# A change to a kernel

A Trainium2 kernel in raw Bass. Each change is traced through the code before it is run; then its result is given, and at the end why.

## The inputs

From the reference program:

~~~python
kernel_name = 'mk_seq_postln_d2_jaxref_r8_b4c302'
~~~

The reference program's inputs, by name, type and shape:

~~~text
L0_attn_x: float32 [2, 512, 512]
L0_attn_Wqkv: float32 [512, 384]
L0_attn_bqkv: float32 [384]
L0_attn_Wo: float32 [128, 512]
L0_attn_bo: float32 [512]
L0_ffn_ln_w: float32 [512]
L0_ffn_gate_w: float32 [1792, 512]
L0_ffn_up_w: float32 [1792, 512]
L0_ffn_down_w: float32 [512, 1792]
L1_attn_w_qkv: float32 [768, 512]
L1_attn_b_qkv: float32 [768]
L1_attn_w_o: float32 [512, 512]
L1_attn_b_o: float32 [512]
L1_ffn_gate_w: float32 [513, 3]
L1_ffn_gate_b: float32 [3]
L1_ffn_w1: float32 [3, 512, 512]
L1_ffn_b1: float32 [3, 512]
L1_ffn_w2: float32 [3, 512, 512]
L1_ffn_b2: float32 [3, 512]
~~~

## The kernel

This version passes the check below. Parts that the changes do not touch are left out, as marked.

~~~python
from contextlib import ExitStack
import numpy as np
import concourse.bass as bass
from concourse import mybir
from concourse.alu_op_type import AluOpType as ALU
ACT = mybir.ActivationFunctionType
F32 = mybir.dt.float32
F32R = mybir.dt.float32r
BF16 = mybir.dt.bfloat16
F16 = mybir.dt.float16
AX = mybir.AxisListType
P = 128
B = 2
S = 512
H = 512
T = S // P
HT = H // P
D0 = H // 4
F = 1792
NI = F // P
# ... lines 21 to 26 stand in the diff
VW = 3 * HD + 1
QK = (NH + NKV) * HD
QKV1 = QK + NKV * HD
# ... lines 30 to 32 left out
SCALE1 = float(HD) ** -0.5
SHIFT1 = 14 * float(np.log(2.0))
MASKED = -1e30
RING = 4
CHUNK = 3 * H
# ... lines 38 to 43 stand in the diff
    for b in range(B):
        chunks += [("w_ffn", i, 3 * H) for i in range(NI)]
    for b in range(B):
        chunks += [("w_qkv1", i, CHUNK) for i in range(2)] + [("w_o1", i, 2 * H) for i in range(2)]
    for b in range(B):
        chunks += [("w_moe", i, 2 * H) for i in range(E * FE)]
    return chunks
def post_ln_layers(nc, dram):
# ... lines 52 to 56 left out
    with ctx:
# ... lines 58 to 69 left out
        def region(base, items):
            out = []
            for name, shape, dt in items:
                out.append(at(name, shape, dt, base))
                base += size(shape, dt)
            assert base <= limit, (items[-1][0], base, limit)
            return out, base
        def sem(name):
            return ctx.enter_context(nc.semaphore(name))
        xs = [sb(f"xs{b}", [P, T, H], F32) for b in range(B)]
        XTh = sb("XTh", [P, HT, S], F32R)
        XTl = sb("XTl", [P, HT, S], F32R)
        ident = sb("ident", [P, P], F32)
        identb = sb("identb", [P, P], BF16)
        maskb = sb("maskb", [P, P], BF16)
        maskT = sb("maskT", [P, P], BF16)
# ... lines 86 to 111 left out
        fwh, f_end = region(f_end, [(f"fwh{i}", [P, 3 * H], F32R) for i in range(WSLOTS)])
        fwl, f_end = region(f_end, [(f"fwl{i}", [P, 3 * H], F32R) for i in range(WSLOTS)])
# ... lines 114 to 118 left out
        (Ph0, Ph1, Pl0, Pl1), p_end = region(base, [
            ("Ph0", [P, PW], F16), ("Ph1", [P, PW], F16), ("Pl0", [P, PW], F16), ("Pl1", [P, PW], F16)])
        Ph, Pl = [Ph0, Ph1], [Pl0, Pl1]
        (w1h, w1l, qkv0, qkv1, rot0, rot1, t2), end = region(base, [
            ("w1h", [P, HT, QKV1], F32R), ("w1l", [P, HT, QKV1], F32R), ("qkv0", [P, QKV1], F32),
            ("qkv1", [P, QKV1], F32), ("rot0", [P, QK], F32), ("rot1", [P, QK], F32), ("t2", [P, QK], F32)])
        qkv, rot = [qkv0, qkv1], [rot0, rot1]
        assert end <= p_end
        Pf, pf_end = region(p_end, [(f"Pf{i}", [P, 1024], F32) for i in range(3)])
# ... lines 128 to 138 stand in the diff
        mwh, m_end = region(base, [(f"mwh{i}", [P, 2 * H], F32R) for i in range(WSLOTS)])
        mwl, m_end = region(m_end, [(f"mwl{i}", [P, 2 * H], F32R) for i in range(WSLOTS)])
        (gwr, gwh, gwl, lgT, lg, asum, awt, asum2, rat, gb, wsum), m_end = region(m_end, [
            ("gwr", [P, HT, P], F32), ("gwh", [P, HT, P], F32R), ("gwl", [P, HT, P], F32R), ("lgT", [P, S], F32),
            ("lg", [P, T, E], F32), ("asum", [P, T], F32), ("awt", [P, 2, T], F32), ("asum2", [P, 2], F32),
            ("rat", [P, 2], F32), ("gb", [P, 2, E], F32), ("wsum", [P, 2, T], F32)])
        g, m_end = region(m_end, [(f"g{i}", [P, T, E], F32) for i in range(17)])
        assert m_end <= p_end
        ea, m_end = region(p_end, [(f"ea{i}", [P, S], F32) for i in range(2)])
        eah, m_end = region(m_end, [(f"eah{i}", [P, S], F32R) for i in range(2)])
        eal, m_end = region(m_end, [(f"eal{i}", [P, S], F32R) for i in range(2)])
        assert m_end <= pf_end
        (b2b, zacc), m_end = region(pf_end + PAIRS * S * 4, [("b2b", [P, E, H], F32), ("zacc", [P, T, H], F32)])
        assert m_end <= pf_end + (PAIRS + NKV) * S * 4
        ps = ctx.enter_context(nc.psum_tensor("ps", [P, 8, 512], F32))
        A0BANKS = ((4, 7, 0), (0, 3, 4))
        A1BANKS = ((0, 4), (4, 0))
# ... lines 156 to 161 stand in the diff
        s_wlo = sem("weights_lo")
        s_yread = sem("y_read")
        s_tp = sem("transposed")
# ... lines 165 to 172 left out
        s_lnout = sem("ln_out")
# ... lines 174 to 180 left out
        s_fhi, s_flo, s_fdn = sem("f_h_hi"), sem("f_h_lo"), sem("f_down")
        s_init = sem("a1_operands_init")
        s_q, s_qe = sem("a1_qkv_full"), sem("a1_qkv_read")
        s_rot, s_qhi, s_qlo, s_v = sem("a1_rotated"), sem("a1_qk_hi"), sem("a1_qk_lo"), sem("a1_v_parts")
        s_tq, s_eq, s_ek = sem("a1_qk_transposed"), sem("a1_q_operand"), sem("a1_k_operand")
        s_s1, s_mx = sem("a1_scores_for_max"), sem("a1_max")
        s_mt, s_mth, s_mtl, s_md = sem("a1_maxT"), sem("a1_maxT_hi"), sem("a1_maxT_lo"), sem("a1_max_rows")
        s_s2, s_p, s_ph, s_pl = sem("a1_scores"), sem("a1_probs"), sem("a1_p_hi"), sem("a1_p_lo")
        s_o, s_oe = sem("a1_out"), sem("a1_out_read")
        s_cos, s_xb = sem("a1_x_cos"), sem("a1_residual_bias")
        s_gw, s_lgT, s_lgTe, s_lg, s_as, s_rt, s_rk, s_rkb, s_w = (
            sem("m_gate_w"), sem("m_logitsT"), sem("m_logitsT_read"), sem("m_logits"), sem("m_abs"), sem("m_ratio"),
            sem("m_rank"), sem("m_rank_bc"), sem("m_weights"))
# ... lines 194 to 197 left out
        s_out = sem("out_written")
        N_CONST_DMA = 2
        def f32(ap):
            return ap.bitcast(F32)
        def rope(ap):
# ... lines 203 to 216 stand in the diff
        def _(sp):
            sp.dma_start(smallc[:], dram["smallc"]).then_inc(s_const_dma, 16)
            def load(n):
                name, i, cols = chunks[n]
                if n >= RING:
                    sp.wait_ge(s_wlo, n - RING + 1)
                src = dram[name] if i is None else dram[name][i]
                sp.dma_start(raw[n % RING][:, 0:cols], src).then_inc(s_raw[n % RING], 16)
            load(0)
# ... lines 226 to 232 stand in the diff
                    for dst, name, bc in ((cosb, "cosb", False), (sinb, "sinb", False), (bq1, "bq1", True),
                                          (bo1, "bo1", True)):
                        src = dram[name].partition_broadcast(P) if bc else dram[name]
                        sp.dma_start(dst[:], src).then_inc(s_a1d, 16)
# ... lines 237 to 243 left out
            for b in range(B):
                for _ in range(2):
                    load(n)
                    n += 1
# ... lines 248 to 260 stand in the diff
            sp.dma_start(b2b[:], dram["b2"].partition_broadcast(P)).then_inc(s_gwd, 16)
            sp.dma_start(gb[:], dram["gb"].partition_broadcast(P)).then_inc(s_gwd, 16)
            while n < len(chunks):
# ... lines 264 to 272 stand in the diff
            nc.gpsimd.memset(shift[:], SHIFT1)
            nc.gpsimd.memset(onesf[:], 1.0).then_inc(s_const, 1)
            nc.gpsimd.memset(ident[:], 0.0).then_inc(s_pchain, 1)
            nc.gpsimd.memset(row0[:], 0.0).then_inc(s_pchain, 1)
            nc.gpsimd.memset(maskb[:], 0.0).then_inc(s_pchain, 1)
            nc.gpsimd.memset(maskT[:], 0.0).then_inc(s_pchain, 1)
            pool.wait_ge(s_pchain, 2)
            nc.gpsimd.affine_select(out=ident[:], in_=ident[:], compare_op=ALU.not_equal, fill=1.0, base=0,
# ... lines 281 to 289 left out
            for b in range(B):
                if b == 0:
                    pool.wait_ge(s_fdn, NI * B)
                    nc.gpsimd.memset(f32(Kop[:]), 0.0)
                    nc.gpsimd.memset(Vs[:, :, :, VW - 1:VW], 1.0).then_inc(s_init, 1)
                if b:
                    pool.wait_ge(s_o, 2 * NKV * b)
                    pool.wait_ge(s_pl, 6 * NKV * b)
                    pool.wait_ge(s_tp, 4 * (TPP["O1", b - 1] + 1))
# ... lines 299 to 304 left out
                for t in range(T):
# ... lines 306 to 311 left out
                    nc.gpsimd.tensor_tensor(rope(rot[t % 2][:]), rope(x[:, 0:QK]), table(cosb, t),
                                            ALU.mult).then_inc(s_cos, 1)
                    v = x[:, QK:].rearrange("p (g d) -> p g d", d=HD)
                    r3 = vr[:].rearrange("p (g d) -> p g d", d=HD)
                    part = lambda k: Vs[:, t, :, k * HD:(k + 1) * HD]
                    for k, (op, src) in enumerate(((None, v), ((v, 0), r3), (None, r3), ((r3, 1), part(2)))):
                        if k:
                            pool.wait_ge(s_v, 4 * bt + k)
                        if op is None:
                            nc.gpsimd.tensor_copy(part(k // 2), src).then_inc(s_v, 1)
                        else:
                            nc.gpsimd.tensor_tensor(src, op[0], part(op[1]), ALU.subtract).then_inc(s_v, 1)
                pool.wait_ge(s_tplo, 4 * (TP["A1", b] + 1))
                pool.wait_ge(s_a1d, 64)
                nc.gpsimd.tensor_tensor(xs[b][:], xs[b][:], bo1[:, None, :].to_broadcast([P, T, H]),
                                        ALU.add).then_inc(s_xb, 1)
                for gg in range(NKV):
                    for u in range(6):
                        n_u = (b * NKV + gg) * 6 + u
                        cols = UW[u]
                        slot = Pf[n_u % 3]
                        pool.wait_ge(s_p, n_u + 1)
                        gi = b * NKV + gg
                        if gi >= 2:
                            pool.wait_ge(s_o, 2 * (gi - 1))
# ... lines 337 to 340 left out
        def _(act):
            def evac(out, in_, sm, func=ACT.Identity, **kw):
                return nc.scalar.activation(out, in_, func, **kw).then_inc(sm, 1)
            def tp_hi(key, scale=None):
                for h in range(HT):
                    act.wait_ge(s_tp, 4 * TPP[key] + h + 1)
                    kw = {} if scale is None else {"scale": scale[:, h:h + 1]}
                    dst = OTh1 if key[0] == "O1" else XTh
                    evac(dst[:, h, :], ps[:, TPB[key] + h, :], s_tphi, **kw)
            def ln_std(key):
                act.wait_ge(s_var, LN[key] + 1)
                nc.scalar.activation(std[:], mv[:, :, 1], ACT.Sqrt, bias=eps[:]).then_inc(s_std, 1)
            def split_hi(n, out):
                cols = chunks[n][2]
# ... lines 355 to 360 stand in the diff
            def rms(b):
                act.wait_ge(s_lnout, 4 * (LN["A0", b] + 1))
                if b:
                    act.wait_ge(s_tp, 4 * b)
                for t in range(T):
                    last = nc.scalar.activation(nx[:, t, :], xs[b][:, t, :], ACT.Square, accum_out=ss[:, t:t + 1])
                last.then_inc(s_achain, 1)
# ... lines 368 to 374 stand in the diff
                    evac(XTh[:, h, :], xT[:, h, :], s_tphi)
            x_hi(0)
            split_hi(1, wo0h[:])
            for b in range(B):
                q0, v0, o0 = A0BANKS[b]
                for k, out in enumerate((QTh, KTh, vT)):
                    act.wait_ge(s_a0qkv, 3 * b + k + 1)
# ... lines 382 to 387 stand in the diff
                    act.wait_ge(s_a0nm, T * b + q + 1)
                    nc.scalar.activation(P0[:, q, :], ps[:, o0 + q, :], ACT.Exp, bias=nm0[:, q:q + 1], scale=SCALE0,
                                         accum_out=sum0[:, q:q + 1]).then_inc(s_a0p, 1)
                for k in range(T):
                    act.wait_ge(s_a0pt, T * b + k + 1)
                    evac(PTh[:, k, :], ps[:, q0 + k, :], s_a0pthi)
                if b + 1 < B:
                    x_hi(b + 1)
                act.wait_ge(s_a0ot, b + 1)
# ... lines 397 to 404 stand in the diff
                if b == 0:
                    ln_std(("A0", 1))
                for i in range(NI):
                    gi = b * NI + i
                    n += 1
                    if gi + 1 < B * NI:
# ... lines 411 to 420 left out
                    evac(hhi[gi % 2][:], hh[gi % 2][:], s_fhi)
                    if b == 0 and i == 4:
# ... lines 423 to 434 stand in the diff
                        u = 5 * (b * T + t) + k
                        act.wait_ge(s_tq, u + 1)
                        evac(Qop[:, 4 * k:4 * k + 4, t * P:(t + 1) * P],
                             ps[:, ob + u % 4, :].rearrange("p (a q) -> p a q", a=4), s_eq)
                ob = A1BANKS[b][1]
                for t in range(T):
# ... lines 441 to 444 left out
                    r = rot[t % 2][:, 0:NH * HD].rearrange("p (h d) -> p h d", d=HD)
                    o = Qs[t % 2][:].rearrange("p h (k d) -> p h k d", d=HD)
                    for k in (0, 2):
                        nc.scalar.activation(o[:, :, k, :], r, ACT.Identity)
                    r = rot[t % 2][:, NH * HD:].rearrange("p (h d) -> p h d", d=HD)
                    o = (Ks0, Ks1)[t % 2][:].rearrange("p h (k d) -> p h k d", d=HD)
                    nc.scalar.activation(o[:, :, 0, :], r, ACT.Identity)
                    nc.scalar.activation(o[:, :, 1, :], r, ACT.Identity).then_inc(s_qhi, 1)
# ... lines 453 to 460 stand in the diff
                        act.wait_ge(s_s2, n_u + 1)
                        if n_u >= 3:
                            act.wait_ge(s_pl, n_u - 2)
                        banks = 1 if u == 5 else 2
                        r0 = 2 * (n_u % 3)
                        src = ps[:, r0:r0 + banks, 0:UW[u] // banks]
                        nc.scalar.activation(Pf[n_u % 3][:, 0:UW[u]].rearrange("p (a n) -> p a n", a=banks), src,
                                             ACT.Exp, bias=shift[:], scale=SCALE1).then_inc(s_p, 1)
# ... lines 469 to 476 stand in the diff
            for b in range(B):
                if b == 0:
                    act.wait_ge(s_gwd, 64)
# ... lines 480 to 486 stand in the diff
                    if gi + 1 < B * E * FE:
                        if gi + 1 >= WSLOTS:
                            act.wait_ge(s_e2, gi - WSLOTS + 2)
                        split_hi(n, mwh[(gi + 1) % WSLOTS][:])
# ... lines 491 to 510 left out
        def _(dve):
            steps = [0]
            def step(ins):
                steps[0] += 1
                ins.then_inc(s_chain, 1)
                dve.wait_ge(s_chain, steps[0])
            def sub(out, a, hi, sm):
                return nc.vector.tensor_tensor(out, a, f32(hi), ALU.subtract).then_inc(sm, 1)
            def split_lo(n, out, hi):
                cols = chunks[n][2]
                dve.wait_ge(s_whi, n + 1)
                sub(out, raw[n % RING][:, 0:cols], hi, s_wlo)
            def tp_lo(key, scale=None):
                n = TP[key]
                for h in range(HT):
                    dve.wait_ge(s_tphi, 4 * n + h + 1)
                    bank = TPB[key] + h
                    if scale is None:
                        hi, lo = (OTh1, OTl1) if key[0] == "O1" else (XTh, XTl)
                        sub(lo[:, h, :], ps[:, bank, :], hi[:, h, :], s_tplo)
                    else:
                        nc.vector.scalar_tensor_tensor(XTl[:, h, :], ps[:, bank, :], scale[:, h:h + 1],
                                                       f32(XTh[:, h, :]), ALU.mult, ALU.subtract).then_inc(s_tplo, 1)
# ... lines 534 to 540 left out
            def ln_apply(key, z, out):
                dve.wait_ge(s_var, LN[key] + 1)
                dve.wait_ge(s_std, LN[key] + 1)
                step(nc.vector.reciprocal(rstd[:], std[:]))
                for t in range(T):
                    nc.vector.tensor_scalar(out[:, t, :], z[:, t, :], mv[:, t, 0:1], rstd[:, t:t + 1], ALU.subtract,
                                            ALU.mult).then_inc(s_lnout, 1)
                dve.wait_ge(s_lnout, 4 * (LN[key] + 1))
            def add_y(key, bank, x, ready=None):
# ... lines 550 to 554 left out
                dve.wait_ge(s_yread, LN[key] + 1)
            def normed_rms(b):
                dve.wait_ge(s_fss, b + 1)
                step(nc.vector.reciprocal(ss[:], rr[:]))
                for t in range(T):
                    nc.vector.tensor_scalar(nx[:, t, :], xs[b][:, t, :], ss[:, t:t + 1], None,
                                            ALU.mult).then_inc(s_fnx, 1)
            flat = lambda t: t[:].rearrange("p a n -> p (a n)")
            split_lo(0, flat(w0l), flat(w0h))
# ... lines 564 to 570 stand in the diff
            x_lo(0)
            split_lo(1, wo0l[:], wo0h[:])
# ... lines 573 to 578 stand in the diff
                    nc.vector.scalar_tensor_tensor(lo[:], ps[:, q0 + k, :], smallc[:, BQ + k:BQ + k + 1], f32(hi[:]),
                                                   ALU.add, ALU.subtract).then_inc(s_a0lo, 1)
                dve.wait_ge(s_a0vhi, b + 1)
                sub(flat(Vl0), ps[:, v0, :], flat(Vh0), s_a0vlo)
                for q in range(T):
                    dve.wait_ge(s_a0s, T * b + q + 1)
                    step(nc.vector.reduce_max(mx0[:, q:q + 1], ps[:, o0 + q, :], AX.X))
                    nc.vector.tensor_scalar(nm0[:, q:q + 1], mx0[:, q:q + 1], -SCALE0, None,
# ... lines 587 to 592 stand in the diff
                if b + 1 < B:
                    x_lo(b + 1)
# ... lines 595 to 601 stand in the diff
                for t in range(T):
                    dve.wait_ge(s_y, 4 * Y["A0", b] + t + 1)
                    last = nc.vector.scalar_tensor_tensor(xs[b][:, t, :], ps[:, q0 + t, :], rs0[:, t:t + 1],
                                                          xb0[:, t, :], ALU.mult, ALU.add)
                last.then_inc(s_yread, 1)
                dve.wait_ge(s_yread, b + 1)
                ln_stats(("A0", b), xs[b])
# ... lines 609 to 611 left out
            for b in range(B):
                if b:
                    tp_lo(("F0", b), smallc[:, LNW:LNW + HT])
                for i in range(NI):
# ... lines 616 to 621 left out
                    nc.vector.tensor_tensor(hh[gi % 2][:], sg[gi % 2][:], ps[:, 6 + gi % 2, :],
                                            ALU.mult).then_inc(s_fh, 1)
                    dve.wait_ge(s_fhi, gi + 1)
                    sub(hlo[gi % 2][:], hh[gi % 2][:], hhi[gi % 2][:], s_flo)
                    if b == 0 and i == 1:
                        ln_apply(("A0", 1), xs[1], xs[1])
                    if b == 0 and i == 5:
                        normed_rms(1)
                    if b == 1 and i == 0:
                        add_y(("F0", 0), 0, xs[0])
                    if b == 1 and i == 1:
# ... lines 633 to 645 stand in the diff
                    dve.wait_ge(s_fdn, NI * B)
                    add_y(last_key, 0, last_x)
# ... lines 648 to 650 left out
                def k_operands(t):
                    u = 5 * (b * T + t) + 4
                    dve.wait_ge(s_tq, u + 1)
                    src = ps[:, ob + u % 4, :].rearrange("p (a q) -> p a q", a=4)
# ... lines 655 to 658 left out
                for t in range(T):
                    bt = b * T + t
                    dve.wait_ge(s_q, bt + 1)
                    if t >= 2:
                        dve.wait_ge(s_v, 4 * (bt - 1))
                    x, r = qkv[t % 2], rot[t % 2]
                    nc.vector.tensor_tensor(x[:], ps[:, pb + 2 * (t % 2):pb + 2 * (t % 2) + 2, :].rearrange(
                        "p a n -> p (a n)")[:, 0:QKV1], bq1[:], ALU.add).then_inc(s_qe, 1)
# ... lines 667 to 672 left out
                    nc.vector.tensor_tensor(r[:], r[:], t2[:], ALU.add).then_inc(s_rot, 1)
# ... lines 674 to 689 left out
                for p in range(PAIRS):
                    for u in range(3):
                        n_u = (b * PAIRS + p) * 3 + u
                        r0 = 2 * (n_u % 2)
# ... lines 694 to 725 stand in the diff
                        dve.wait_ge(s_ph, n_u + 1)
# ... lines 727 to 738 stand in the diff
                        split_lo(n + k, flat(w1l[:, 2 * k:2 * k + 2, :]), flat(w1h[:, 2 * k:2 * k + 2, :]))
            for b in range(B):
                x = xs[b]
                dve.wait_ge(s_gwd, 64)
                if b == 0:
# ... lines 744 to 754 stand in the diff
                w = g[16]
                def strengths():
                    step(nc.vector.tensor_reduce(asum[:], x[:], AX.X, ALU.add, apply_absolute_value=True))
                    nc.vector.tensor_tensor(wsum[:, 0, :], asum[:], awt[:, 0, :], ALU.mult)
                    step(nc.vector.tensor_tensor(wsum[:, 1, :], asum[:], awt[:, 1, :], ALU.mult))
                    for k in range(2):
                        last = nc.vector.reduce_sum(asum2[:, k:k + 1], wsum[:, k, :], AX.X)
# ... lines 762 to 774 left out
                def top_two():
# ... lines 776 to 786 left out
                    tt(col(g[9], 2), col(g[8], 1), col(g[8], 2), ALU.add).then_inc(s_rk, 1)
# ... lines 788 to 846 left out
        def _(pe):
            mm = nc.tensor.matmul
# ... lines 849 to 852 left out
            def transposes(key, src):
                for h in range(HT):
                    for t in range(T):
                        last = nc.tensor.transpose(ps[:, TPB[key] + h, t * P:(t + 1) * P], src[:, t, h * P:(h + 1) * P], ident[:])
                    last.then_inc(s_tp, 1)
            def xt_ready(key, h):
                pe.wait_ge(s_tplo, 4 * TP[key] + h + 1)
            tok = lambda t: slice(t * P, (t + 1) * P)
# ... lines 861 to 904 left out
            for b in range(B):
                def down(gi):
                    pe.wait_ge(s_flo, gi + 1)
                    i = gi % NI
                    if i == 0:
                        pe.wait_ge(s_yread, LN["F0", b])
# ... lines 911 to 931 left out
                pe.wait_ge(s_fh, NI * (b + 1))
# ... lines 933 to 935 left out
                else:
                    pe.wait_ge(s_lnout, 4 * (LN["F0", 0] + 1))
                    transposes(("A1", 0), xs[0])
                down(b * NI + NI - 1)
            for b in range(B):
# ... lines 941 to 944 left out
                if b == 0:
                    pe.wait_ge(s_yread, LN["A1", b])
                pb, ob = A1BANKS[b]
                def project(t):
# ... lines 949 to 951 left out
                    r0 = pb + 2 * (t % 2)
# ... lines 953 to 957 left out
                def operands(t):
                    bt = b * T + t
                    pe.wait_ge(s_qlo, bt + 1)
                    if b and t == 0:
                        pe.wait_ge(s_yread, LN["A1", b])
                    for k in range(5):
# ... lines 964 to 970 left out
                        for a in range(4):
                            if k < 4:
                                src = Qs[t % 2][:, 8 * k + 2 * a:8 * k + 2 * a + 2, :]
                            else:
                                src = (Ks0, Ks1)[t % 2][:, 2 * a:2 * a + 2, :]
# ... lines 976 to 985 left out
                for p in range(PAIRS):
                    G = p // 4
                    for u in range(3):
                        n_u = (b * PAIRS + p) * 3 + u
                        r0 = 2 * (n_u % 2)
                        if n_u % (3 * PAIRS) >= 2:
                            pe.wait_ge(s_mx, n_u - 1)
                        if u < 2:
                            q = 3 - u
                            for s in range(2):
                                mm(ps[:, r0 + s, 0:(q + 1) * P], Qop[:, p, tok(q)], Kop[:, 2 * G + s, 0:(q + 1) * P],
                                   start=True, stop=False)
                                last = mm(ps[:, r0 + s, q * P:(q + 1) * P], identb[:], maskb[:], start=False,
                                          stop=True)
                        else:
                            for q in range(2):
                                w = (q + 1) * P
                                out = ps[:, r0 + q, 0:2 * w].rearrange("p (s k) -> p s k", s=2)
                                mm(out, Qop[:, p, tok(q)], Kop[:, 2 * G:2 * G + 2, 0:w], start=True, stop=False)
# ... lines 1005 to 1078 stand in the diff
                    for h in range(HT):
                        last = mm3(ps[:, t, :], OTh1[:, h, tok(t)], OTl1[:, h, tok(t)], wo1h[:, h, :], wo1l[:, h, :],
                                   h == 0, h == HT - 1)
                    last.then_inc(s_y, 1)
            for b in range(B):
                pe.wait_ge(s_gw, 2)
                def second(gi):
                    i = gi % (E * FE)
                    pe.wait_ge(s_el, gi + 1)
                    if gi == 0:
                        pe.wait_ge(s_yread, LN["M", 0])
# ... lines 1090 to 1095 left out
                for i in range(E * FE):
# ... lines 1097 to 1119 left out
                    if i == 1:
                        pe.wait_ge(s_as, b + 1)
                        mm(ps[:, 6, 0:2], onesf[:], asum2[:], start=True, stop=True).then_inc(s_rkb, 1)
                    if i == 3:
                        pe.wait_ge(s_rk, 2 * (b + 1))
                        mm(ps[:, 6, 8:8 + E], row0[:], g[9][:, 0, :], start=True, stop=True).then_inc(s_rkb, 2)
                if b == 0:
# ... lines 1127 to 1129 left out
                    pe.wait_ge(s_lnout, 4 * (LN["A1", 1] + 1))
# ... lines 1131 to 1154 left out
        down.T.reshape(NI, P, H)], axis=2)
# ... lines 1156 to 1175 left out
def kernel(**inputs):
# ... lines 1177 to 1180 left out
    dram = {n: nc.dram_tensor(f"in_{n}", arrays[n].shape, mybir.dt.from_np(arrays[n].dtype),
                              kind="ExternalInput").ap() for n in _IN}
    dram["out"] = nc.dram_tensor("out_0", (B, P, T, H), F32, kind="ExternalOutput").ap()
# ... lines 1184 to 1186 left out
~~~

## The check

Each version is built for the chip and then run in the instruction-level simulator with its race detector on. The run must end, and the outputs must be finite and agree with the reference within bounds. A version can fail by a data race, a semaphore race, a deadlock, NaN or inf, wrong values, a read of memory that it has not written, or a refusal by the build. The simulator fills memory that was never written with NaN and refuses most reads of bytes that still belong to an earlier tile.

## Change 1, to the kernel above

~~~diff
--- before.py
+++ after.py
@@ -21,6 +21,7 @@
 NH, NKV, HD = 32, 8, 16
 GROUP = NH // NKV
 PAIRS = NH // 2
+HP = PAIRS // 2
 HR = 64
 E = 3
 FE = H // P
@@ -38,6 +39,7 @@
 VISION = int(S * 0.3)
 UW = (1024, 1024, 768, 768, 1024, 512)
 UO = tuple(sum(UW[:u]) for u in range(6))
+W1_AT = (NI - 2, NI - 1)
 WSLOTS = 3
 def split_chunks():
     chunks = [("w_qkv0", None, HT * 3 * D0), ("w_o0", None, H)]
@@ -128,11 +130,13 @@
         (Qs0, Ks0, Ks1), end = region(p_end, [
             ("Qs0", [P, NH, HR], F32R), ("Ks0", [P, NKV, HR], F32R), ("Ks1", [P, NKV, HR], F32R)])
         assert end <= pf_end <= a0_end
-        (Qop, Kop, Vs, Otok, mtok, mTh, mTl, osum, orec, vr, OTh1, OTl1), a_end = region(pf_end, [
+        (Qop, Kop, Vs, Otok, mtok, mTh0, mTh1, mTl0, mTl1, osum, orec, vr, OTh1, OTl1), a_end = region(pf_end, [
             ("Qop", [P, PAIRS, S], F32R), ("Kop", [P, NKV, S], F32R), ("Vs", [P, T, NKV, VW], BF16),
-            ("Otok", [P, T, H], F32), ("mtok", [P, 2, PAIRS, T], F32), ("mTh", [P, P], F32R),
-            ("mTl", [P, P], F32R), ("osum", [P, 8, HD], F32), ("orec", [P, 8], F32), ("vr", [P, NKV * HD], F32),
+            ("Otok", [P, T, H], F32), ("mtok", [P, 2, 2, HP, T], F32),
+            ("mTh0", [2 * HP * T, P], F32R), ("mTh1", [2 * HP * T, P], F32R), ("mTl0", [2 * HP * T, P], F32R),
+            ("mTl1", [2 * HP * T, P], F32R), ("osum", [P, 16, HD], F32), ("orec", [P, 16], F32), ("vr", [P, NKV * HD], F32),
             ("OTh1", [P, HT, S], F32R), ("OTl1", [P, HT, S], F32R)])
+        mTh, mTl = [mTh0, mTh1], [mTl0, mTl1]
         Qs = [Qs0, at("Qs1", [P, NH, HR], F32R, pf_end + size([P, PAIRS, S], F32R) + size([P, NKV, S], F32R)
                       + size([P, T, NKV, VW], BF16))]
         (wo1h, wo1l), _ = region(pf_end, [("wo1h", [P, HT, H], F32R), ("wo1l", [P, HT, H], F32R)])
@@ -156,6 +160,7 @@
         BQ, LNW, B1C = 0, 3, 8
         s_const_dma = sem("const_dma")
         s_const = sem("const_made")
+        s_xT_in = [sem(f"xT_in{b}") for b in range(B)]
         s_x_in = [sem(f"x_in{b}") for b in range(B)]
         s_raw = [sem(f"raw_landed{i}") for i in range(RING)]
         s_whi = sem("weights_hi")
@@ -203,14 +208,13 @@
             return ap.rearrange("p (h i c) -> p h i c", h=NH + NKV, c=2)
         def table(t, k):
             return t[:, k, None, :].to_broadcast([P, NH + NKV, HD]).rearrange("p h (i c) -> p h i c", c=2)
-        TP = {("A0", 0): 0, ("A0", 1): 1, ("F0", 0): 2, ("F0", 1): 3, ("A1", 0): 4, ("O1", 0): 5, ("A1", 1): 6,
-              ("O1", 1): 7, ("M", 0): 8, ("M", 1): 9}
-        TPP = {("F0", 0): 0, ("F0", 1): 1, ("A1", 0): 2, ("O1", 0): 3, ("A1", 1): 4, ("O1", 1): 5, ("M", 0): 6,
-               ("M", 1): 7}
+        TP = {("A0", 0): 0, ("A0", 1): 1, ("F0", 0): 2, ("F0", 1): 3, ("A1", 0): 4, ("A1", 1): 5, ("O1", 0): 6,
+              ("M", 0): 7, ("O1", 1): 8, ("M", 1): 9}
+        TPP = {key: k - 2 for key, k in TP.items()}
         LN = {("A0", 0): 0, ("A0", 1): 1, ("F0", 0): 2, ("F0", 1): 3, ("A1", 0): 4, ("A1", 1): 5, ("M", 0): 6,
               ("M", 1): 7}
         Y = {("A0", 0): 0, ("A0", 1): 1, ("A1", 0): 2, ("A1", 1): 3}
-        TPB = {("F0", 0): 4, ("F0", 1): 4, ("A1", 0): 4, ("O1", 0): 0, ("A1", 1): 4, ("O1", 1): 0, ("M", 0): 4,
+        TPB = {("F0", 0): 4, ("F0", 1): 4, ("A1", 0): 4, ("O1", 0): 4, ("A1", 1): 0, ("O1", 1): 4, ("M", 0): 0,
                ("M", 1): 4}
         block = ctx.enter_context(nc.Block())
         @block.sync
@@ -226,7 +230,7 @@
             for b in range(B):
                 if b:
                     sp.wait_ge(s_tplo, HT * b)
-                sp.dma_start(xT[:], dram["xT"][b]).then_inc(s_x_in[b], 16)
+                sp.dma_start(xT[:], dram["xT"][b]).then_inc(s_xT_in[b], 16)
                 sp.dma_start(xs[b][:], dram["x"][b]).then_inc(s_x_in[b], 16)
                 if b == 0:
                     sp.dma_start(bo0[:], dram["bo0"].partition_broadcast(P)).then_inc(s_const_dma, 16)
@@ -248,13 +252,16 @@
                 load(n)
                 load(n + 1)
                 n += 2
-                sp.wait_ge(s_mth, b + 1)
-                sp.wait_ge(s_mtl, b + 1)
-                for k, mt in enumerate((mTh, mTl)):
-                    for s in range(2):
-                        row = HR * s + 3 * HD + k
-                        dst = f32(Qop[row:row + 1, :, :]).rearrange("o p (t q) -> o (p t) q", q=P)
-                        sp.dma_start(dst, f32(mt[HR * s:HR * (s + 1), :])).then_inc(s_md, 16)
+                for half in range(2):
+                    sp.wait_ge(s_mth, 2 * b + half + 1)
+                    sp.wait_ge(s_mtl, 2 * b + half + 1)
+                    for k, mt in enumerate((mTh, mTl)):
+                        for s in range(2):
+                            row = HR * s + 3 * HD + k
+                            dst = f32(Qop[row:row + 1, HP * half:HP * (half + 1), :]).rearrange(
+                                "o p (t q) -> o (p t) q", q=P)
+                            src = f32(mt[half][HP * T * s:HP * T * (s + 1), :])
+                            sp.dma_start(dst, src).then_inc(s_md, 16)
             sp.wait_ge(s_o, 2 * NKV * B)
             for dst, name, bc in ((gwr, "gwr", False), (awt, "awt", False)):
                 sp.dma_start(dst[:], dram[name]).then_inc(s_gwd, 16)
@@ -264,9 +271,10 @@
                 load(n)
                 n += 1
             for b in range(B):
-                sp.wait_ge(s_lnout, 4 * (LN["M", b] + 1))
-                sp.dma_start(dram["out"][b], xs[b][:]).then_inc(s_out, 16)
-            sp.wait_ge(s_out, 16 * B)
+                for t in range(T):
+                    sp.wait_ge(s_lnout, 4 * LN["M", b] + t + 1)
+                    sp.dma_start(dram["out"][b, :, t, :], xs[b][:, t, :]).then_inc(s_out, 16)
+            sp.wait_ge(s_out, 16 * B * T)
         @block.gpsimd
         def _(pool):
             nc.gpsimd.memset(eps[:], LN_EPS)
@@ -355,6 +363,7 @@
                 act.wait_ge(s_raw[n % RING], 16 * (n // RING + 1))
                 evac(out, raw[n % RING][:, 0:cols], s_whi)
             flat = lambda t: t.rearrange("p a n -> p (a n)")
+            tok = lambda t: slice(t * P, (t + 1) * P)
             split_hi(0, flat(w0h[:]))
             act.wait_ge(s_const, 5)
             act.wait_ge(s_const_dma, 16 * N_CONST_DMA)
@@ -368,7 +377,7 @@
                 act.wait_ge(s_achain, b + 1)
                 nc.scalar.activation(rr[:], ss[:], ACT.Sqrt, bias=eps[:], scale=1.0 / H).then_inc(s_fss, 1)
             def x_hi(b):
-                act.wait_ge(s_x_in[b], 32)
+                act.wait_ge(s_xT_in[b], 16)
                 if b:
                     act.wait_ge(s_a0qkv, 3 * b)
                 for h in range(HT):
@@ -382,6 +391,7 @@
                     evac(out[:], ps[:, q0 + k, :], s_a0act, bias=smallc[:, BQ + k:BQ + k + 1])
                 if b:
                     rms(0)
+                    split_hi(2, fwh[0][:])
                 act.wait_ge(s_a0vt, b + 1)
                 evac(Vh0[:].rearrange("p t d -> p (t d)"), ps[:, v0, :], s_a0vhi)
                 for q in range(T):
@@ -397,8 +407,6 @@
                 evac(OTh[:], ps[:, o0, :], s_a0othi)
                 if b == 0:
                     ln_std(("A0", 0))
-                else:
-                    split_hi(2, fwh[0][:])
             n = 2
             for b in range(B):
                 tp_hi(("F0", b), smallc[:, LNW:LNW + HT])
@@ -423,12 +431,13 @@
                         rms(1)
                     if b == 1 and i == 3:
                         ln_std(("F0", 0))
-                    if b == 1 and i == NI - 2:
-                        for k in range(2):
-                            split_hi(2 + NI * B + k, flat(w1h[:, 2 * k:2 * k + 2, :]))
+                    if b == 1 and i in W1_AT:
+                        k = W1_AT.index(i)
+                        split_hi(2 + NI * B + k, flat(w1h[:, 2 * k:2 * k + 2, :]))
             for b in range(B):
                 n += 2
-                tp_hi(("A1", b))
+                if b == 0:
+                    tp_hi(("A1", 0))
                 act.wait_ge(s_init, b + 2)
                 def q_operands(t):
                     for k in range(4):
@@ -453,8 +462,9 @@
                     if t == 1:
                         ln_std(("F0", 1) if b == 0 else ("A1", 0))
                 q_operands(T - 1)
-                act.wait_ge(s_mt, b + 1)
-                evac(mTh[:], ps[:, 4, 0:P], s_mth)
+                for half in range(2):
+                    act.wait_ge(s_mt, 2 * b + half + 1)
+                    evac(mTh[half][:], ps[0:2 * HP * T, 4, tok(half)], s_mth)
                 for gg in range(NKV):
                     for u in range(6):
                         n_u = (b * NKV + gg) * 6 + u
@@ -469,8 +479,9 @@
                 for k in range(2):
                     split_hi(n, flat(wo1h[:, 2 * k:2 * k + 2, :]))
                     n += 1
+                tp_hi(("A1", 1) if b == 0 else ("M", 0))
+                tp_hi(("O1", b))
                 act.wait_ge(s_o, 2 * NKV * (b + 1))
-                tp_hi(("O1", b))
                 if b == 0:
                     for k in range(2):
                         split_hi(n + k, flat(w1h[:, 2 * k:2 * k + 2, :]))
@@ -480,7 +491,8 @@
                     evac(gwh[:], gwr[:], s_gw)
                 if b == 0:
                     split_hi(n, mwh[0][:])
-                tp_hi(("M", b))
+                else:
+                    tp_hi(("M", b))
                 for i in range(E * FE):
                     gi = b * E * FE + i
                     n += 1
@@ -564,7 +576,7 @@
             dve.wait_ge(s_const, 5)
             nc.vector.tensor_copy(identb[:], ident[:]).then_inc(s_const, 1)
             def x_lo(b):
-                dve.wait_ge(s_x_in[b], 32)
+                dve.wait_ge(s_xT_in[b], 16)
                 for h in range(HT):
                     dve.wait_ge(s_tphi, 4 * b + h + 1)
                     sub(XTl[:, h, :], xT[:, h, :], XTh[:, h, :], s_tplo)
@@ -573,6 +585,7 @@
             dve.wait_ge(s_const_dma, 16 * N_CONST_DMA)
             for b in range(B):
                 q0, v0, o0 = A0BANKS[b]
+                dve.wait_ge(s_x_in[b], 16)
                 step(nc.vector.tensor_tensor(xb0[:], xs[b][:], bo0[:, None, :].to_broadcast([P, T, H]), ALU.add))
                 for k, (lo, hi) in enumerate(((QTl, QTh), (KTl, KTh))):
                     dve.wait_ge(s_a0act, 3 * b + k + 1)
@@ -587,6 +600,7 @@
                                             ALU.mult).then_inc(s_a0nm, 1)
                 if b:
                     normed_rms(0)
+                    split_lo(2, fwl[0][:], fwh[0][:])
                 for k in range(T):
                     dve.wait_ge(s_a0pthi, T * b + k + 1)
                     sub(PTl[:, k, :], ps[:, q0 + k, :], PTh[:, k, :], s_a0ptlo)
@@ -595,7 +609,6 @@
                 dve.wait_ge(s_a0othi, b + 1)
                 sub(OTl[:], ps[:, o0, :], OTh[:], s_a0otlo)
                 if b:
-                    split_lo(2, fwl[0][:], fwh[0][:])
                     tp_lo(("F0", 0), smallc[:, LNW:LNW + HT])
                 dve.wait_ge(s_a0p, T * (b + 1))
                 step(nc.vector.reciprocal(rs0[:], sum0[:]))
@@ -633,13 +646,14 @@
                         ln_stats(("F0", 0), xs[0])
                     if b == 1 and i == 4:
                         ln_apply(("F0", 0), xs[0], xs[0])
-                    if b == 1 and i == NI - 2:
-                        for k in range(2):
-                            split_lo(2 + NI * B + k, flat(w1l[:, 2 * k:2 * k + 2, :]),
-                                     flat(w1h[:, 2 * k:2 * k + 2, :]))
+                    if b == 1 and i in W1_AT:
+                        k = W1_AT.index(i)
+                        split_lo(2 + NI * B + k, flat(w1l[:, 2 * k:2 * k + 2, :]),
+                                 flat(w1h[:, 2 * k:2 * k + 2, :]))
             for b in range(B):
                 n += 2
-                tp_lo(("A1", b))
+                if b == 0:
+                    tp_lo(("A1", 0))
                 last_key = ("F0", 1) if b == 0 else ("A1", 0)
                 last_x = xs[1] if b == 0 else xs[0]
                 if b == 0:
@@ -694,32 +708,36 @@
                         dve.wait_ge(s_s1, n_u + 1)
                         if u < 2:
                             q = 3 - u
-                            last = nc.vector.reduce_max(mtok[:, :, p, q],
+                            last = nc.vector.reduce_max(mtok[:, p // HP, :, p % HP, q],
                                                         ps[:, r0:r0 + 2, 0:(q + 1) * P], AX.X)
                         else:
                             for q in range(2):
                                 w = (q + 1) * P
                                 last = nc.vector.reduce_max(
-                                    mtok[:, :, p, q],
+                                    mtok[:, p // HP, :, p % HP, q],
                                     ps[:, r0 + q, 0:2 * w].rearrange("p (s k) -> p s k", s=2), AX.X)
                         last.then_inc(s_mx, 1)
-                dve.wait_ge(s_mth, b + 1)
-                sub(mTl[:], ps[:, 4, 0:P], mTh[:], s_mtl)
+                    if p in (HP + 1, PAIRS - 1):
+                        half = int(p > HP + 1)
+                        dve.wait_ge(s_mth, 2 * b + half + 1)
+                        sub(mTl[half][:], ps[0:2 * HP * T, 4, half * P:(half + 1) * P], mTh[half][:], s_mtl)
                 def read_out(gg):
+                    gi = b * NKV + gg
+                    dve.wait_ge(s_o, 2 * (gi + 1))
+                    src = ps[:, 6:8, 0:8 * VW].rearrange("p b (h c) -> p b h c", c=VW)
+                    nc.vector.reciprocal(orec[:].rearrange("p (b h) -> p b h", b=2), src[:, :, :, VW - 1])
                     for k in range(2):
-                        n_o = 2 * (b * NKV + gg) + k
-                        dve.wait_ge(s_o, n_o + 1)
-                        src = ps[:, 6 + k, 0:8 * VW].rearrange("p (h c) -> p h c", c=VW)
-                        nc.vector.reciprocal(orec[:], src[:, :, VW - 1])
-                        step(nc.vector.tensor_reduce(osum[:], src[:, :, 0:3 * HD].rearrange(
-                            "p h (k d) -> p h d k", k=3), AX.X, ALU.add))
-                        G, s = gg // 2, gg % 2
-                        dst = Otok[:, 2 * k:2 * k + 2, :].rearrange("p t (g j s d) -> p t g j s d", g=4, j=4, s=2)
-                        nc.vector.tensor_tensor(
-                            dst[:, :, G, :, s, :], osum[:].rearrange("p (t j) d -> p t j d", t=2),
-                            orec[:].rearrange("p (t j) -> p t j", t=2)[:, :, :, None].to_broadcast([P, 2, 4, HD]),
-                            ALU.mult).then_inc(s_oe, 1)
-                        dve.wait_ge(s_oe, n_o + 1)
+                        last = nc.vector.tensor_reduce(osum[:, 8 * k:8 * k + 8, :],
+                                                       src[:, k, :, 0:3 * HD].rearrange("p h (k d) -> p h d k", k=3),
+                                                       AX.X, ALU.add)
+                    step(last)
+                    G, s = gg // 2, gg % 2
+                    dst = Otok[:].rearrange("p t (g j s d) -> p t g j s d", g=4, j=4, s=2)
+                    nc.vector.tensor_tensor(
+                        dst[:, :, G, :, s, :], osum[:].rearrange("p (t j) d -> p t j d", t=T),
+                        orec[:].rearrange("p (t j) -> p t j", t=T)[:, :, :, None].to_broadcast([P, T, 4, HD]),
+                        ALU.mult).then_inc(s_oe, 1)
+                    dve.wait_ge(s_oe, gi + 1)
                 for gg in range(NKV):
                     for u in range(6):
                         n_u = (b * NKV + gg) * 6 + u
@@ -727,12 +745,13 @@
                         sl = slice(UO[u], UO[u] + UW[u])
                         nc.vector.tensor_tensor(Pl[gg % 2][:, sl], Pf[n_u % 3][:, 0:UW[u]], Ph[gg % 2][:, sl],
                                                 ALU.subtract).then_inc(s_pl, 1)
-                    if gg:
-                        read_out(gg - 1)
-                read_out(NKV - 1)
+                        if gg and u == 5:
+                            read_out(gg - 1)
                 for k in range(2):
                     split_lo(n, flat(wo1l[:, 2 * k:2 * k + 2, :]), flat(wo1h[:, 2 * k:2 * k + 2, :]))
                     n += 1
+                tp_lo(("A1", 1) if b == 0 else ("M", 0))
+                read_out(NKV - 1)
                 tp_lo(("O1", b))
                 if b == 0:
                     for k in range(2):
@@ -744,11 +763,11 @@
                     dve.wait_ge(s_gw, 1)
                     sub(flat(gwl), flat(gwr), flat(gwh), s_gw)
                     split_lo(n, mwl[0][:], mwh[0][:])
-                tp_lo(("M", b))
-                if b == 0:
                     dve.wait_ge(s_xb, B)
                     add_y(("A1", 1), 0, xs[1], 4 * Y["A1", 1])
                     ln_stats(("A1", 1), xs[1])
+                else:
+                    tp_lo(("M", b))
                 col = lambda t, k: t[:, :, k:k + 1]
                 bc = lambda a: a.to_broadcast([P, T, E])
                 tt = nc.vector.tensor_tensor
@@ -1005,74 +1024,86 @@
                                 last = mm(out[:, :, q * P:w], identb[:], maskb[:, None, :].to_broadcast([P, 2, P]),
                                           start=False, stop=True)
                         last.then_inc(s_s1, 1)
-                pe.wait_ge(s_mx, 3 * PAIRS * (b + 1))
-                nc.tensor.transpose(ps[:, 4, 0:P], mtok[:].rearrange("p s h t -> p (s h t)"), ident[:]).then_inc(s_mt, 1)
-                pe.wait_ge(s_mtl, b + 1)
-                pe.wait_ge(s_md, 64 * (b + 1))
-                def scores(gg):
+                    if p in (HP, PAIRS - 1):
+                        half = int(p > HP)
+                        pe.wait_ge(s_mx, 3 * (b * PAIRS + HP * (half + 1)))
+                        nc.tensor.transpose(ps[0:2 * HP * T, 4, tok(half)],
+                                            mtok[:, half].rearrange("p s h t -> p (s h t)"), ident[:]).then_inc(s_mt, 1)
+                def scores(gg, u):
                     G, s = gg // 2, gg % 2
+                    n_u = (b * NKV + gg) * 6 + u
+                    r0 = 2 * (n_u % 3)
+                    if n_u % (6 * NKV) >= 3:
+                        pe.wait_ge(s_p, n_u - 2)
+                    kt = (0, 0, 1, 1, 2, 3)[u]
+                    lhsT = Kop[:, 2 * G + s, tok(kt)]
+                    if u < 4:
+                        for a in range(2):
+                            j = 2 * (u % 2) + a
+                            mm(ps[:, r0 + a, 0:S - kt * P], lhsT, Qop[:, 4 * G + j, kt * P:S], start=True,
+                               stop=False)
+                        for a in range(2):
+                            last = mm(ps[:, r0 + a, 0:P], identb[:], maskT[:], start=False, stop=True)
+                    elif u == 4:
+                        for a in range(2):
+                            j = 4 * G + 2 * a
+                            mm(ps[:, r0 + a, :].rearrange("p (j q) -> p j q", j=2), lhsT,
+                               Qop[:, j:j + 2, 2 * P:S], start=True, stop=False)
+                        for a in range(2):
+                            last = mm(ps[:, r0 + a, :].rearrange("p (j q) -> p j q", j=2)[:, :, 0:P], identb[:],
+                                      maskT[:, None, :].to_broadcast([P, 2, P]), start=False, stop=True)
+                    else:
+                        out = ps[:, r0, :].rearrange("p (j q) -> p j q", j=4)
+                        mm(out, lhsT, Qop[:, 4 * G:4 * G + 4, 3 * P:S], start=True, stop=False)
+                        last = mm(out, identb[:], maskT[:, None, :].to_broadcast([P, 4, P]), start=False,
+                                  stop=True)
+                    last.then_inc(s_s2, 1)
+                def values(gg, q):
+                    gi = b * NKV + gg
+                    if q == 0:
+                        if gg:
+                            pe.wait_ge(s_oe, gi)
+                        else:
+                            pe.wait_ge(s_v, 4 * T * (b + 1))
+                    pe.wait_ge(s_pl, 6 * gi + (2, 4, 5, 6)[q])
+                    for j in range(4):
+                        c = ((q % 2) * 4 + j) * VW
+                        out = ps[:, 6 + q // 2, c:c + VW]
+                        for kt in range(q + 1):
+                            o = (UO[j // 2] + (j % 2) * 512 + q * P, UO[2 + j // 2] + (j % 2) * 384 + (q - 1) * P,
+                                 UO[4] + j * 256 + (q - 2) * P, UO[5] + j * P)[kt]
+                            for part in (Ph, Pl):
+                                last = mm(out, part[gg % 2][:, o:o + P], Vs[:, kt, gg, :],
+                                          start=kt == 0 and part is Ph, stop=kt == q and part is Pl)
+                    if q % 2:
+                        last.then_inc(s_o, 1)
+                for gg in range(NKV):
+                    if gg == 0:
+                        pe.wait_ge(s_mx, 3 * PAIRS * (b + 1))
+                    if gg % (NKV // 2) == 0:
+                        half = gg // (NKV // 2)
+                        pe.wait_ge(s_md, 64 * (2 * b + half + 1))
                     for u in range(6):
-                        n_u = (b * NKV + gg) * 6 + u
-                        r0 = 2 * (n_u % 3)
-                        if n_u % (6 * NKV) >= 3:
-                            pe.wait_ge(s_p, n_u - 2)
-                        kt = (0, 0, 1, 1, 2, 3)[u]
-                        lhsT = Kop[:, 2 * G + s, tok(kt)]
-                        if u < 4:
-                            for a in range(2):
-                                j = 2 * (u % 2) + a
-                                mm(ps[:, r0 + a, 0:S - kt * P], lhsT, Qop[:, 4 * G + j, kt * P:S], start=True,
-                                   stop=False)
-                            for a in range(2):
-                                last = mm(ps[:, r0 + a, 0:P], identb[:], maskT[:], start=False, stop=True)
-                        elif u == 4:
-                            for a in range(2):
-                                j = 4 * G + 2 * a
-                                mm(ps[:, r0 + a, :].rearrange("p (j q) -> p j q", j=2), lhsT,
-                                   Qop[:, j:j + 2, 2 * P:S], start=True, stop=False)
-                            for a in range(2):
-                                last = mm(ps[:, r0 + a, :].rearrange("p (j q) -> p j q", j=2)[:, :, 0:P], identb[:],
-                                          maskT[:, None, :].to_broadcast([P, 2, P]), start=False, stop=True)
-                        else:
-                            out = ps[:, r0, :].rearrange("p (j q) -> p j q", j=4)
-                            mm(out, lhsT, Qop[:, 4 * G:4 * G + 4, 3 * P:S], start=True, stop=False)
-                            last = mm(out, identb[:], maskT[:, None, :].to_broadcast([P, 4, P]), start=False,
-                                      stop=True)
-                        last.then_inc(s_s2, 1)
-                def values(gg):
-                    gi = b * NKV + gg
-                    if gg == 0:
-                        pe.wait_ge(s_v, 4 * T * (b + 1))
-                    pe.wait_ge(s_pl, 6 * (gi + 1))
-                    if gg:
-                        pe.wait_ge(s_oe, 2 * gi)
-                    for q in range(T):
-                        for j in range(4):
-                            c = ((q % 2) * 4 + j) * VW
-                            out = ps[:, 6 + q // 2, c:c + VW]
-                            for kt in range(q + 1):
-                                o = (UO[j // 2] + (j % 2) * 512 + q * P, UO[2 + j // 2] + (j % 2) * 384 + (q - 1) * P,
-                                     UO[4] + j * 256 + (q - 2) * P, UO[5] + j * P)[kt]
-                                for part in (Ph, Pl):
-                                    last = mm(out, part[gg % 2][:, o:o + P], Vs[:, kt, gg, :],
-                                              start=kt == 0 and part is Ph, stop=kt == q and part is Pl)
-                        if q % 2:
-                            last.then_inc(s_o, 1)
-                for gg in range(NKV):
-                    scores(gg)
-                    if gg:
-                        values(gg - 1)
-                values(NKV - 1)
-                pe.wait_ge(s_oe, 2 * NKV * (b + 1))
-                transposes(("O1", b), Otok)
+                        if gg == 0 and u == 2:
+                            pe.wait_ge(s_mtl, 2 * b + 2)
+                        scores(gg, u)
+                        if gg and u in (1, 2, 3, 4):
+                            values(gg - 1, u - 1)
+                pe.wait_ge(s_p, 6 * NKV * (b + 1))
                 if b == 0:
                     pe.wait_ge(s_lnout, 4 * (LN["F0", 1] + 1))
                     transposes(("A1", 1), xs[1])
                 else:
                     pe.wait_ge(s_lnout, 4 * (LN["A1", 0] + 1))
                     transposes(("M", 0), xs[0])
+                for q in range(T):
+                    values(NKV - 1, q)
+                pe.wait_ge(s_oe, NKV * (b + 1))
+                transposes(("O1", b), Otok)
                 n += 2
                 pe.wait_ge(s_wlo, n)
+                for h in range(HT):
+                    xt_ready(("A1", 1) if b == 0 else ("M", 0), h)
                 for h in range(HT):
                     xt_ready(("O1", b), h)
                 for t in range(T):
~~~

### Trace

1. Hunks in order.
 - HP=8; W1_AT=(12,13).
 - mTh/mTl become two [64,128] tiles each. mtok becomes [P,2,2,8,4]; osum and orec double.
 - New s_xT_in per batch. TP/TPP are renumbered. TPB moves O1 to bank 4, and ("A1",1) and ("M",0) to bank 0.
 - SP: xT lands on s_xT_in; max rows go to Qop in two halves on s_md; output goes per t on s_out.
 - ACT: x_hi waits s_xT_in; split_hi(2) is earlier; w1 splits at i=12 and 13; maxT is evacuated in halves; tp_hi is reordered.
 - DVE: the same moves, `mtok[:, p // HP, ...]`, sub in halves, read_out over two banks with s_oe once per group.
 - PE: transposes of mtok halves in bank 4; scores and values interleaved per unit; s_md waited per half; the next batch's transposes come before the last values.

2. Space: mTh/mTl grow from 1024 to 2048 bytes per partition, osum from 512 to 1024, orec from 32 to 64. That is about 1.6 KB; the base is left out, so no total can be formed.

3. Transpose numbering. PE emits F0/0, F0/1, A1/0, A1/1, O1/0, M/0, O1/1, M/1, where TPP is 0 to 7. ACT's tp_hi and DVE's tp_lo run A1/0, A1/1, O1/0, M/0, O1/1, M/1, where TP is 4 to 9. The pool's `4 * (TPP["O1", b - 1] + 1)` is 20, which the fifth group reaches. Closed.

4. Banks at the end of a batch. Does ("A1",1) in banks 0-3 hit scores still being read? `pe.wait_ge(s_p, 6 * NKV * (b + 1))` follows the last exp. O1 in banks 4-7 follows `pe.wait_ge(s_oe, NKV * (b + 1))`, so read_out(7) has left banks 6 and 7. The y matmuls into banks 0-3 come after xt_ready for both keys, and tp_lo itself waits on tp_hi. Closed.

5. Does the early transpose deadlock? ACT's tp_hi needs only s_tp. DVE's tp_lo before read_out(7) needs s_tphi. PE emits those transposes before values(7), needing s_p=48 and s_lnout, both reachable. DVE has already issued the Pl subtracts that values(7) needs. Closed.

6. Group loop, gg=1: scores(1,0), scores(1,1), values(0,0) at s_pl 2, scores(1,2), values(0,1) at 4, then 5 and 6. The probabilities for kt=0 are u=0,1, for kt=1 u=2,3, then 4 and 5, so the counts match. DVE's read_out(0) after u=5 waits s_o 2, raised by values(0,3) before scores(1,5). Middle trip gg=4: values(3,0) waits s_oe 3, set by read_out(2) in DVE's trip 3. At gg=7, values(6,0) waits s_oe 6. Pool's write of Ph for gi waits s_o 2*(gi-1), so values of gi-2 have finished. No cycle.

7. read_out: c=(q%2)*4+j in bank 6+q//2 gives order (q,j), as `(t j)` with t=T. `step(last)` follows the reciprocal and both reduces. Closed.

8. Half transposes. At p=8 PE waits s_mx 24 and writes ps[0:64,4,0:128]; scores use banks 0-3. mtok half 0 holds p 0-7, all reduced. DVE at p=9 waits s_mth 1 and subtracts. The second transpose waits s_mx 48, raised by DVE after that subtract, so bank 4 is not shared in time. Before bank 4 takes scores at u=2 (r0=4), `pe.wait_ge(s_mtl, 2 * b + 2)` stands. Row order s,h,t gives 32 rows per s, matching the 8x4 destination. Closed.

9. Does the half-0 DMA into Qop overlap max-score reads? It writes Qop[row, 0:8], and s_mx 24 proves that those eight pairs' scores were read. Pairs 8-15 use other columns. Closed.

10. Who counts s_md? Each half issues 2x2 DMAs with `.then_inc(s_md, 16)`, 64 per half. For b=0, half 0 goes out after s_mth 1 and s_mtl 1, half 1 after s_mth 2 and s_mtl 2. SP waits on nothing that half 0's DMAs complete. PE's first s_md wait is `pe.wait_ge(s_md, 64 * (2 * b + half + 1))` at gg=0, after all max scores; the half-1 transpose, evacuation and subtract need no s_md value. So half 1's four DMAs can be issued while half 0's are unfinished.

11. Does queue order save the wait for 64? The Trainium skill's page "DMA: Bandwidth & Descriptors" says completion is not FIFO per issuing engine, and that a wait for 16·(k+1) on a semaphore shared by two DMAs in flight can pass before the earlier one has landed. Here up to eight are in flight and 128 increments may be outstanding when 64 is awaited. Half-1 increments can fill the count, and scores(0,0) then reads Qop[:, 0, ...] rows 48, 49, 112, 113 unordered with half 0's writes. The time between halves is long but no wait enforces it. At gg=4 the wait for 128 takes all. In b=1 the same happens at 192 against 256. The finding stands.

12. The removed code waited 64*(b+1), every DMA issued so far, so no subset could stand in for another.

13. Remaining: s_x_in is split so that each wait takes its one DMA. s_out is awaited only at 128, the total. The w1 splits keep chunk order: chunk 29 is split before 30 at i=12, then 31 at i=13. The early split into fwh[0] depends on region bases left out; it cannot be decided here. The s_a1d and s_gwd waits of 64 are untouched.

14. Weighing: the only fault on the printed lines is the partial wait on s_md with both halves outstanding. It is a wait that different increments can meet, present in the structure on every schedule and reached at gg=0 of the first batch. The dependent read of Qop would be a data race as its consequence, but the semaphore comes first. The forecast is a semaphore race.

Verdict before the run: it fails with a semaphore race (chance of passing: 13 in 100).

### Result

The version failed with a semaphore race.

~~~text
SemaphoreRace: SP (I-276) increments semaphore 162:a1_max_rows from 64 to 80 and is not ordered after PE (I-5202)'s wait for it >= 64, which can be met by SP (I-270) (incremented it to 16), SP (I-271) (incremented it to 32), SP (I-272) (incremented it to 48), SP (I-273) (incremented it to 64) and also by SP (I-271) (incremented it to 32), SP (I-272) (incremented it to 48), SP (I-273) (incremented it to 64) and this update: on hardware the wait may pass after either.
~~~

## Trying a fix

Steps 10 and 11 already found this fault. The message's wait for at least 64 is PE's at gg=0 of batch 0; I-270 to I-273 are half 0's four DMAs, and I-276, from 64 to 80, is a half-1 DMA that can replace I-270.

~~~diff
--- before.py
+++ after.py
@@ -256,4 +256,6 @@
                     sp.wait_ge(s_mth, 2 * b + half + 1)
                     sp.wait_ge(s_mtl, 2 * b + half + 1)
+                    if half:
+                        sp.wait_ge(s_md, 64 * (2 * b + 1))
                     for k, mt in enumerate((mTh, mTl)):
                         for s in range(2):
~~~

SP now issues half 1 only after half 0's 64 increments, so no half-1 increment can replace one that PE counted. Batch 1's half 0 already follows PE's wait for 128 through s_mt and s_mth. The SP wait needs only DMAs already issued, so it adds no cycle, and it takes no space or semaphore. Other waits take whole totals. The risk is a second fault behind the first, likely in left-out bank or region reuse. Chance of passing: 77 in 100.

The patched version passed the check.

The patch cures the fault in the build and simulator; it was not run on a chip. It orders more than needed: it gives up the overlap of half 0's DMAs with half 1's and keeps the rest of the change. "Other waits take whole totals" is false: the `s_raw` waits take `16 * (n // RING + 1)`, a running count. `load` protects them by waiting on `s_wlo` before reusing a slot. No other printed place needs mending.

## Why change 1 failed

The rule comes from the message, and from the Trainium skill's DMA page: DMAs in flight that share a semaphore can fill each other's count. Among DMAs, an increment that a wait did not count is safe only when it is ordered after that wait or after the increments that it counted.

Before the change, the next batch's DMAs came behind PE's wait, through `s_mt` and `s_mth`.

A chip can be harmed: that page reports stale reads on trn2 from this pattern. Half 0's head start may make it rare per run (untimed and not run).

The trace in hindsight. The forecast was right. Step 10 decided it, by asking what SP waits for between the halves and finding nothing that half 0's DMAs complete; step 11 added the queue rule. Their counts hold when recounted.

Step 13 left the early split into `fwh[0]` open because region bases are left out, and step 2 could form no space total. The patched version keeps those lines, so the result settles both for the build and the simulator. In step 11, "The time between halves is long" is an untimed estimate.

To carry over. When a batch of DMAs on one semaphore is cut into parts with a wait per part, check that each later part is ordered after the earlier part's wait or after the earlier part has landed; if it is ordered after neither, the partial count does not identify which DMAs landed.
